# A change to a kernel

A Trainium2 kernel in raw Bass. Each change is traced through the code before it is run; then its result is given, and at the end why.

## The kernel

This version passes the check below. Parts that the changes do not touch are left out, as marked.

~~~python
from contextlib import ExitStack
import concourse.bass as bass
from concourse import mybir
ALU = mybir.AluOpType
ACT = mybir.ActivationFunctionType
AX = mybir.AxisListType
F32 = mybir.dt.float32
BF16 = mybir.dt.bfloat16
I32 = mybir.dt.int32
U32 = mybir.dt.uint32
U8 = mybir.dt.uint8
RMAX = bass.bass_isa.ReduceOp.max
# ... lines 13 to 17 left out
QT = S // P
CH = 512
QC = S // CH
H = 16
DH = D // H
# ... lines 23 to 101 left out
def project(nc, G, A, tag, srcT, nk, wq, wk, wv, bq, bk, bv, rope, mask, V):
    kt = tiles_of(nk)
    NQK = 2 * KC
    with ExitStack() as stack:
# ... lines 106 to 201 left out
        def _(act):
# ... lines 203 to 232 left out
                nc.scalar.activation(parts[:, u % 2, 0, 0:n], full[:, u % 2, 0:n], ACT.Copy).then_inc(split, 1)
                act.wait_ge(rest_done, 2 * u + 1)
                nc.scalar.activation(parts[:, u % 2, 1, 0:n], rest[:, 0:n], ACT.Copy).then_inc(split, 1)
                act.wait_ge(rest_done, 2 * u + 2)
                nc.scalar.activation(parts[:, u % 2, 2, 0:n], rest[:, 0:n], ACT.Copy).then_inc(split, 1)
            act.wait_ge(v_clear, 4)
            for t, (a, m) in enumerate(kt):
                act.wait_ge(v_formed, t + 1)
                nc.scalar.activation(V[0:m, t, :, 0:DH],
                                     vbanks[t % 2][0:m, 0:D].rearrange("p (h d) -> p h d", h=H),
                                     ACT.Copy).then_inc(v_taken, 1)
        @block.vector
        def _(dve):
            if rope:
                dve.wait_ge(loaded, n_loads * 16)
            for u, (w, oc) in enumerate(units):
                n = S if w == 0 else nk
                if rope:
                    scale = 0.25 if w == 0 else 1.0
                    for c, (a, m) in enumerate(chunks[u]):
                        at = (ends[u - 1] if u else 0) + c
                        dve.wait_ge(formed, at + 1)
                        if at:
                            dve.wait_ge(roped, at)
                        nc.vector.scalar_tensor_tensor(out=part[:, 0, 0:m], in0=banks[(2 * at) % 4][:, 0:m],
                                                       scalar=scale, in1=cos[:, a:a + m], op0=ALU.mult,
                                                       op1=ALU.mult).then_inc(r_chain, 1)
                        nc.vector.scalar_tensor_tensor(out=part[:, 1, 0:m], in0=banks[(2 * at + 1) % 4][:, 0:m],
                                                       scalar=scale, in1=sin[:, a:a + m], op0=ALU.mult,
                                                       op1=ALU.mult).then_inc(taken, 1)
                        dve.wait_ge(r_chain, at + 1)
                        dve.wait_ge(taken, at + 1)
                        nc.vector.tensor_tensor(full[:, u % 2, a:a + m], part[:, 0, 0:m], part[:, 1, 0:m],
                                                ALU.add).then_inc(roped, 1)
                dve.wait_ge(split, 3 * u + 1)
                if rope:
                    dve.wait_ge(roped, ends[u])
                nc.vector.tensor_tensor(rest[:, 0:n], full[:, u % 2, 0:n], parts[:, u % 2, 0, 0:n],
                                        ALU.subtract).then_inc(rest_done, 1)
                dve.wait_ge(split, 3 * u + 2)
                nc.vector.tensor_tensor(rest[:, 0:n], rest[:, 0:n], parts[:, u % 2, 1, 0:n],
                                        ALU.subtract).then_inc(rest_done, 1)
            dve.wait_ge(v_clear, 4)
            if mask is not None:
                dve.wait_ge(loaded, n_loads * 16)
                nc.vector.tensor_scalar(maskf[:, 0:nk], maskb[:, 0:nk], 1.0, -NEG, ALU.subtract,
                                        ALU.mult).then_inc(masked, 1)
                dve.wait_ge(masked, 1)
            nc.vector.tensor_copy(G.mask_row[:], maskf[:]).then_inc(masked, 1)
def load_head(nc, G, eng, h, nk, Kb, Qm, Qt, sem):
    slot = h & (SLOTS - 1)
    count = 0
    for j, (qp, kp) in enumerate(SPLITS):
        rows = slice(j * DH, (j + 1) * DH)
        eng.dma_start(Kb[rows, bass.ds(slot * S, nk)], G.k_parts[kp, bass.ds(h * DH, DH), 0:nk]).then_inc(sem, 16)
        count += 1
        for Q in (Qm, Qt):
            if Q is not None:
                eng.dma_start(Q[rows, bass.ds(slot * S, S)], G.q_parts[qp, bass.ds(h * DH, DH), :]).then_inc(sem, 16)
                count += 1
    return count
def attend_top(nc, G, tag, nk, V):
    kt = tiles_of(nk)
    NKT = len(kt)
    key_chunks = tiles_of(nk, CH)
    NSEG = 64
    seg_w = nk // NSEG
    segs = [(j * seg_w, seg_w if j < NSEG - 1 else nk - j * seg_w) for j in range(NSEG)]
    DEEP = 3
# ... lines 302 to 307 stand in the diff
        Qm = s.sb("q_stack_max", [ROWS, SLOTS * S], BF16)
        Qt = s.sb("q_stack_cut", [ROWS, SLOTS * S], BF16)
        score = s.sb("score", [P, 4, nk])
        cand = s.sb("cand", [P, 2, NSEG + 3, 8])
        deeps = [s.sb(f"deep{b}", [P, 9]) for b in range(2)]
        eighths = [s.sb(f"eighth{b}", [P, 1]) for b in range(2)]
        tops = [s.sb(f"top{b}", [P, 8 * ROUNDS]) for b in range(2)]
        top_full = s.sb("top_full", [P, 8 * ROUNDS])
        flag, anyflag = s.sb("flag", [P, 4]), s.sb("anyflag", [P, 4])
        stat = s.sb("stat", [P, 2 * QT])
        stat_head = s.sb("stat_head", [P, 2 * QT])
        statT = s.sb("statT", [2 * QT, P])
        stat_rest = s.sb("stat_rest", [2 * QT, P])
        stat_parts = s.sb("stat_parts", [2 * QT, 3, P], BF16)
        expd = s.sb("expd", [P, 2, CH])
        chosen = s.sb("chosen", [P, 2, CH])
        prob = s.sb("prob", [P, 2, QC, CH])
        Vh = s.sb("v_head", [P, 2, 2 * DH])
        O_out = s.sb("o_out", [P, CH])
        sA = [s.ps(f"by_query{b}", [P, CH]) for b in range(2)]
        yP = [s.ps(f"less_max{b}", [P, CH]) for b in range(2)]
        xP = [s.ps(f"less_cut_ps{b}", [P, CH]) for b in range(2)]
        O = s.ps("o_sum", [P, CH])
        turned = s.ps("turned", [P, CH])
        (ready, loaded, a_formed, a_taken, s_free, y_formed, y_taken, x_formed, x_taken, weighed, staged,
         pv_done, o_formed, o_taken, o_stored, recorded, flagged, reduced, stats_set, st_turned, st_split,
         st_loaded, chose, passed) = (s.sem(x) for x in (
             "ready", "loaded", "a_formed", "a_taken", "s_free", "y_formed", "y_taken", "x_formed",
             "x_taken", "weighed", "staged", "pv_done", "o_formed", "o_taken", "o_stored", "recorded",
             "flagged", "reduced", "stats_set", "st_turned", "st_split", "st_loaded", "chose", "passed"))
        chains = [s.sem("chain0"), s.sem("chain1")]
        full_chain, turn_chain = s.sem("full_chain"), s.sem("turn_chain")
        A_AHEAD, S_AHEAD, Y_AHEAD, X_AHEAD, W_AHEAD, PV_AHEAD, O_AHEAD = 2, 4, 2, 2, 2, 2, 1
        READY = 7
        block = stack.enter_context(nc.Block())
        def hold(eng, *events):
            for sem, n in events:
                eng.wait_ge(sem, n)
# ... lines 346 to 355 stand in the diff
                    search(ha, 0, LAG)
                products(hb, 0, 0)
                with eng.Fori(1, G4) as g:
                    for u in range(4):
# ... lines 360 to 376 stand in the diff
            def load(h):
                load_head(nc, G, sp, h, nk, Kb, Qm, Qt, loaded)
                hold(sp, (loaded, per_head * (h + 1) + SLOTS * 16))
            def stats(h):
                hold(sp, (st_split, h + 1))
                slot = h & (SLOTS - 1)
                for j in range(3):
                    row = slice(SHIFT_ROW + j, SHIFT_ROW + j + 1)
                    sp.dma_start(Qm[row, bass.ds(slot * S, S)], stat_parts[0:QT, j]).then_inc(st_loaded, 16)
                    sp.dma_start(Qt[row, bass.ds(slot * S, S)], stat_parts[QT:2 * QT, j]).then_inc(st_loaded, 16)
                hold(sp, (st_loaded, 96 * (h + 1) + 16))
            sp.sem_inc(st_loaded, 16)
            sp.wait_ge(ready, READY)
            for slot in range(SLOTS):
                sp.dma_start(Kb[MASK_ROW:MASK_ROW + 1, slot * S:(slot + 1) * S], G.mask_row[:]).then_inc(loaded, 16)
            for h in range(4):
                load(h)
                if h >= 2:
                    stats(h - 2)
            with sp.Fori(2, H - 2) as h:
                hold(sp, (o_formed, h - 1))
                load(h + 2)
                stats(h)
            stats(H - 2)
            stats(H - 1)
        @block.gpsimd
        def _(pool):
            nc.gpsimd.memset(Kb[:], 0.0).then_inc(ready, 1)
            pool.wait_ge(ready, 1)
            nc.gpsimd.memset(Kb[MASK_ROW:ROWS, :], 1.0).then_inc(ready, 1)
            pool.wait_ge(ready, 2)
            nc.gpsimd.memset(Qm[MASK_ROW:ROWS, :], 1.0).then_inc(ready, 1)
            pool.wait_ge(ready, 3)
            nc.gpsimd.memset(Qt[MASK_ROW:ROWS, :], 1.0).then_inc(ready, 1)
            pool.wait_ge(ready, 4)
            for b in range(2):
                nc.gpsimd.memset(deeps[b][:, 8:9], -3.0e38).then_inc(ready, 1)
            pool.wait_ge(ready, 6)
            nc.gpsimd.memset(O_out[:], 0.0).then_inc(ready, 1)
            pool.wait_ge(ready, READY)
            pool.sem_inc(weighed, W_AHEAD)
            def reduce(n, u):
# ... lines 419 to 425 stand in the diff
                hold(pool, (pv_done, m - 2 + 1 + PV_AHEAD))
                nc.gpsimd.tensor_copy(Vh[:, b], V[:, bass.ds(j, 1), bass.ds(h, 1), :]).then_inc(staged, 1)
                for c in range(QC):
                    hold(pool, (chose, 4 * m + c + 1), (y_taken, 4 * m + c + 1 + Y_AHEAD))
# ... lines 430 to 436 stand in the diff
                hold(pool, (pv_done, h * NKT + PV_AHEAD))
            heads(pool, search, products, turn, b_start, lambda h: None)
        @block.tensor
        def _(pe):
            pe.wait_ge(ready, READY)
            def search(h, g, u):
                if isinstance(g, int) and g == 0 and u == 0:
                    hold(pe, (loaded, 3 * len(SPLITS) * 16 * (h + 1) + SLOTS * 16))
                n = h * QT + 4 * g + u
                slot = h & (SLOTS - 1)
                for c, (a, w) in enumerate(key_chunks):
                    hold(pe, (a_taken, 4 * n + c - 2 + 1 + A_AHEAD))
                    nc.tensor.matmul(sA[c % 2][:, 0:w],
                                     Qt[0:SHIFT_ROW, bass.ds(slot * S + (4 * g + u) * P, P)],
                                     Kb[0:SHIFT_ROW, bass.ds(slot * S + a, w)],
                                     start=True, stop=True).then_inc(a_formed, 1)
            def by_key(h, j):
                m = h * NKT + j
                slot = h & (SLOTS - 1)
                for c in range(QC):
                    for Q, bank, formed, taken, ahead in ((Qm, yP, y_formed, y_taken, Y_AHEAD),
                                                          (Qt, xP, x_formed, x_taken, X_AHEAD)):
                        hold(pe, (taken, 4 * m + c - 2 + 1 + ahead))
                        nc.tensor.matmul(bank[c % 2][:], Kb[:, bass.ds(slot * S + j * P, P)],
                                         Q[:, bass.ds(slot * S + c * CH, CH)],
                                         start=True, stop=True).then_inc(formed, 1)
            def sums(h, j, b):
                m = h * NKT + j
                hold(pe, (staged, m + 1),
                     (weighed, 4 * (m + 1) + W_AHEAD))
                for c in range(QC):
                    mm = nc.tensor.matmul(O[32 * c:32 * (c + 1), :], Vh[:, b], prob[:, b, c],
                                          start=False, stop=False, skip_group_check=True)
                mm.then_inc(pv_done, 1)
            def products(h, j, b):
                by_key(h, j)
                if not (isinstance(j, int) and j == 0):
                    sums(h, j - 1, 1 - b)
            def turn(h):
                hold(pe, (stats_set, h + 1))
                nc.tensor.transpose(turned[0:2 * QT, 0:P], stat_head[:], G.ident[:]).then_inc(st_turned, 1)
            def b_start(h):
                hold(pe, (o_taken, h + O_AHEAD))
                nc.tensor.matmul(O[:], G.zerob[:, 0:P], G.zerob[:], start=True, stop=False, skip_group_check=True)
                hold(pe, (st_loaded, 96 * (h + 1) + 16))
            def b_end(h):
                sums(h, NKT - 1, (NKT - 1) % 2)
                hold(pe, (pv_done, (h + 1) * NKT + PV_AHEAD))
                pe.sem_inc(o_formed, 1)
            pe.sem_inc(pv_done, PV_AHEAD)
            heads(pe, search, products, turn, b_start, b_end)
        @block.scalar
        def _(act):
            act.sem_inc(a_taken, A_AHEAD)
            act.sem_inc(y_taken, Y_AHEAD)
            act.sem_inc(x_taken, X_AHEAD)
            act.sem_inc(o_taken, O_AHEAD)
            act.sem_inc(o_stored, 16)
            act.wait_ge(ready, READY)
            def search(h, g, u):
                n = h * QT + 4 * g + u
                hold(act, (s_free, n - 4 + 1 + S_AHEAD))
                for c, (a, w) in enumerate(key_chunks):
                    hold(act, (a_formed, 4 * n + c + 1))
                    nc.scalar.activation(score[:, u, a:a + w], sA[c % 2][:, 0:w], ACT.Copy).then_inc(a_taken, 1)
            def products(h, j, b):
                m = h * NKT + j
                for c in range(QC):
                    hold(act, (x_formed, 4 * m + c + 1),
                         (weighed, 4 * m + c - 2 + 1 + W_AHEAD))
                    nc.scalar.activation(chosen[:, c % 2], xP[c % 2][:], ACT.Relu, scale=-STEEP).then_inc(x_taken, 1)
                    hold(act, (y_formed, 4 * m + c + 1))
                    nc.scalar.activation(expd[:, c % 2], yP[c % 2][:], ACT.Exp).then_inc(y_taken, 1)
                    hold(act, (x_taken, 4 * m + c + 1 + X_AHEAD))
                    nc.scalar.activation(chosen[:, c % 2], chosen[:, c % 2], ACT.Exp, scale=-1.0).then_inc(chose, 1)
            def b_end(h):
                hold(act, (o_formed, h + 1),
                     (o_stored, 64 * h + 16))
                nc.scalar.activation(O_out[:], O[:], ACT.Copy).then_inc(o_taken, 1)
                hold(act, (o_taken, h + 1 + O_AHEAD))
                for c in range(QC):
                    act.dma_start(G.sums[bass.ds(h, 1), :, c * CH:(c + 1) * CH],
                                  O_out[32 * c:32 * (c + 1), :]).then_inc(o_stored, 16)
            heads(act, search, products, lambda h: None, lambda h: None, b_end)
            act.wait_ge(o_stored, 64 * H + 16)
        @block.vector
        def _(dve):
            dve.sem_inc(s_free, S_AHEAD)
            dve.wait_ge(ready, READY)
            def largest(values, into, count, at, between=lambda r: None):
                for r in range(2 * ROUNDS - 1):
                    some = into[:, 8 * (r // 2):8 * (r // 2) + 8]
                    between(r)
                    if at + r:
                        dve.wait_ge(count, at + r)
                    if r % 2 == 0:
                        nc.vector.max(some, values).then_inc(count, 1)
                    else:
                        nc.vector.match_replace(values, some, values, -3.0e38).then_inc(count, 1)
                return at + 2 * ROUNDS - 1
            def record(i, source, count):
# ... lines 538 to 544 stand in the diff
                steps = 2 * ROUNDS + 1
                def some_segments(r):
                    for j in range(NSEG * r // steps, NSEG * (r + 1) // steps):
                        if n is not None:
                            a, w = segs[j]
                            seg = nc.vector.max(new[:, j], score[:, u, a:a + w])
                            if j == NSEG - 1:
                                seg.then_inc(count, 1)
                if n is not None:
                    hold(dve, (a_taken, 4 * (n + 1) + A_AHEAD))
                if i1 is None:
                    for r in range(steps):
                        some_segments(r)
                    dve.wait_ge(count, 1)
                    dve.sem_inc(passed, 1)
                    return
                nc.vector.max(deep[:, 0:8], old[:, 0:NSEG, DEEP:8]).then_inc(count, 1)
                nc.vector.tensor_reduce(eighth[:], old[:, 0:NSEG, 7], AX.X, ALU.max).then_inc(count, 1)
                some_segments(0)
                if i2 is not None:
                    check(H * QT - 2 if n is None else n - 2, (u - 2) % 4, i2)
                    if h_done is not None:
                        nc.vector.tensor_copy(stat_head[:], stat[:]).then_inc(stats_set, 1)
                dve.wait_ge(count, 2)
                nc.vector.tensor_copy(old[:, NSEG:NSEG + 3, 0:3], deep[:].rearrange("p (a b) -> p a b", a=3)).then_inc(count, 1)
                dve.sem_clear(other)
                at = largest(old[:, :, 0:DEEP], top, count, 3, lambda r: some_segments(r + 1))
                if n is not None:
# ... lines 573 to 579 stand in the diff
                                        top[:, TOPK:TOPK + 1], ALU.max, ALU.is_gt).then_inc(flagged, 1)
            def check(n, u, i):
                hold(dve, (reduced, n + 1))
                found = dve.value_load(anyflag[0:1, u:u + 1].bitcast(I32), min_val=0, max_val=0x3F800000)
                with dve.If(found > 0):
                    dve.sem_clear(full_chain)
                    at = largest(score[:, u], top_full, full_chain, 0)
                    dve.wait_ge(full_chain, at)
                    record(i, top_full, full_chain)
                    dve.wait_ge(full_chain, at + 2)
                dve.sem_inc(s_free, 1)
            def split_shifts(h):
                dve.sem_clear(turn_chain)
                hold(dve, (st_turned, h + 1),
                     (st_loaded, 96 * h + 16))
                nc.vector.tensor_copy(statT[:], turned[0:2 * QT, 0:P]).then_inc(turn_chain, 1)
                dve.wait_ge(turn_chain, 1)
                nc.vector.tensor_copy(stat_parts[:, 0], statT[:]).then_inc(turn_chain, 1)
                dve.wait_ge(turn_chain, 2)
                nc.vector.tensor_tensor(stat_rest[:], statT[:], stat_parts[:, 0], ALU.subtract).then_inc(turn_chain, 1)
                dve.wait_ge(turn_chain, 3)
                nc.vector.tensor_copy(stat_parts[:, 1], stat_rest[:]).then_inc(turn_chain, 1)
                dve.wait_ge(turn_chain, 4)
                nc.vector.tensor_tensor(stat_rest[:], stat_rest[:], stat_parts[:, 1], ALU.subtract).then_inc(turn_chain, 1)
                dve.wait_ge(turn_chain, 5)
                nc.vector.tensor_copy(stat_parts[:, 2], stat_rest[:]).then_inc(st_split, 1)
                hold(dve, (st_split, h + 1))
            def group(h, g, first, prev_head):
                for u in range(4):
                    n = h * QT + 4 * g + u
                    if isinstance(g, int):
                        i1 = (u - 1) % QT if u >= 1 or not first else None
# ... lines 612 to 618 stand in the diff
            with dve.Fori(0, H - 1) as h:
# ... lines 620 to 626 stand in the diff
def finish(nc, G, A, tag, wo, bo, den_eps):
    with ExitStack() as stack:
        s = Scope(nc, stack, tag)
        w_rows, wT = s.sb("w_rows", [P, KC, D]), s.sb("wT", [P, KC, D])
        bias = s.sb("bias", [1, D])
        num, den = s.sb("num", [P, KC, S]), s.sb("den", [P, KC, S])
        banks = [s.ps(f"bank{b}", [P, CH]) for b in range(4)]
        loaded, turned, w_ready, normed, formed, added = (s.sem(x) for x in (
            "loaded", "turned", "w_ready", "normed", "formed", "added"))
        block = stack.enter_context(nc.Block())
        LOADS = (2 + 2 * H) * 16
        STEPS = KC * (3 if den_eps else 2)
        @block.sync
        def _(sp):
            sp.dma_start(w_rows[:], wo.rearrange("(c p) d -> p c d", p=P)).then_inc(loaded, 16)
            sp.dma_start(bias[:], bo).then_inc(loaded, 16)
            for h in range(H):
                c, r = divmod(h * DH, P)
                sp.dma_start(num[r:r + DH, c], G.sums[h, 0:DH]).then_inc(loaded, 16)
                sp.dma_start(den[r:r + DH, c], G.sums[h, DH:2 * DH]).then_inc(loaded, 16)
        @block.tensor
        def _(pe):
            pe.wait_ge(loaded, LOADS)
            for ic in range(KC):
                for oc in range(KC):
                    mm = nc.tensor.transpose(banks[0][:, ic * D + oc * P:ic * D + (oc + 1) * P],
                                             w_rows[:, oc, ic * P:(ic + 1) * P], G.ident[:])
            mm.then_inc(turned, 1)
            pe.wait_ge(w_ready, 1)
            pe.wait_ge(normed, STEPS)
            for t in range(QT):
                if t >= 4:
                    pe.wait_ge(added, t - 3)
                bank = banks[t % 4][:, 0:D]
                for c in range(KC):
                    nc.tensor.matmul(bank, num[:, c, t * P:(t + 1) * P], wT[:, c], start=(c == 0), stop=False)
                nc.tensor.matmul(bank, G.ones[0:1, 0:P], bias[:], start=False, stop=True).then_inc(formed, 1)
        @block.scalar
        def _(act):
            act.wait_ge(turned, 1)
            nc.scalar.activation(wT[:], banks[0][:].rearrange("p (c d) -> p c d", c=KC), ACT.Copy).then_inc(w_ready, 1)
        @block.vector
        def _(dve):
            dve.wait_ge(loaded, LOADS)
            k = 0
            for c in range(KC):
                if den_eps:
                    nc.vector.tensor_scalar(den[:, c], den[:, c], den_eps, None, ALU.add).then_inc(normed, 1)
                    k += 1
                    dve.wait_ge(normed, k)
                nc.vector.reciprocal(den[:, c], den[:, c]).then_inc(normed, 1)
                k += 1
                dve.wait_ge(normed, k)
                nc.vector.tensor_tensor(num[:, c], num[:, c], den[:, c], ALU.mult).then_inc(normed, 1)
                k += 1
            for t in range(QT):
                dve.wait_ge(formed, t + 1)
                nc.vector.tensor_tensor(G.x_tok[:, t], banks[t % 4][:, 0:D], G.x_tok[:, t], ALU.add).then_inc(added, 1)
    layer_norm(nc, G, A, tag + "n")
def layer_norm(nc, G, A, tag, out=None, affine=None):
    with ExitStack() as stack:
        s = Scope(nc, stack, tag)
        bn = s.sb("bn", [P, QT, 6])
        mv = s.sb("mv", [P, QT, 2])
        dev = s.sb("dev", [P, QT])
        eps = s.sb("eps", [P, 1])
        y_tok = s.sb("y_tok", [P, QT, D]) if affine else G.x_tok
        if affine:
# ... lines 695 to 759 left out
def attend_causal(nc, G, tag, V):
    with ExitStack() as stack:
# ... lines 762 to 776 left out
        (ready, loaded, a_formed, a_taken, y_formed, y_taken, staged, pv_done, o_formed, o_taken,
         o_stored, chain, maxed, stats_set, st_turned, st_split, st_loaded, passed) = (s.sem(x) for x in (
             "ready", "loaded", "a_formed", "a_taken", "y_formed", "y_taken", "staged", "pv_done",
             "o_formed", "o_taken", "o_stored", "chain", "maxed", "stats_set", "st_turned", "st_split",
# ... lines 781 to 785 left out
        def hold(eng, *events):
            for sem, n in events:
                eng.wait_ge(sem, n)
            if eng in (nc.vector, nc.gpsimd, nc.sync):
                eng.sem_inc(passed, 1)
# ... lines 791 to 794 left out
        def heads(eng, step, a_end=None, b_end=None):
            def level(ha, hb, L):
# ... lines 797 to 799 left out
                with eng.Fori(0, 2) as jj:
                    pair(jj)
            def head(ha, hb):
                for L in range(QC):
                    level(ha, hb, L)
                if b_end and hb is not None:
                    b_end(hb)
                if a_end and ha is not None:
                    a_end(ha)
            head(0, None)
            with eng.Fori(0, H - 1) as h:
                head(h + 1, h)
            head(None, H - 1)
        @block.sync
        def _(sp):
# ... lines 815 to 833 left out
            with sp.Fori(2, H - 2) as h:
# ... lines 835 to 837 left out
            stats(H - 2)
            stats(H - 1)
# ... lines 840 to 860 left out
        def _(pe):
# ... lines 862 to 892 left out
            def head(ha, hb):
                if ha is not None:
                    hold(pe, (loaded, 2 * len(SPLITS) * 16 * (ha + 1) + SLOTS * 16))
                if hb is not None:
                    b_start(hb)
                    hold(pe, (st_loaded, 48 * (hb + 1) + 16))
                for i in range(QT):
                    L = i // 4
                    for c in range(QC):
                        if hb is not None and L + c < QC:
                            by_key(hb, i, L + c)
                        if ha is not None and c <= L:
                            by_query(ha, i, c)
                        if hb is not None and i and c == 1:
                            sums(hb, i - 1)
                if hb is not None:
                    b_end(hb)
                if ha is not None:
                    a_end(ha)
# ... lines 912 to 914 left out
            def b_end(h):
                sums(h, QT - 1)
                hold(pe, (pv_done, (h + 1) * QT + PV_AHEAD))
                pe.sem_inc(o_formed, 1)
            def a_end(h):
                hold(pe, (stats_set, h + 1))
                nc.tensor.transpose(turned[0:32, 0:P], stat[:], G.ident[:]).then_inc(st_turned, 1)
            head(0, None)
            with pe.Fori(0, H - 1) as h:
                head(h + 1, h)
            head(None, H - 1)
        @block.scalar
        def _(act):
# ... lines 928 to 939 left out
            def b_end(h):
                hold(act, (o_formed, h + 1),
                     (o_stored, 64 * h + 16))
                nc.scalar.activation(O_out[:], O[:], ACT.Copy).then_inc(o_taken, 1)
                hold(act, (o_taken, h + 1 + O_AHEAD))
                for c in range(QC):
                    act.dma_start(G.sums[bass.ds(h, 1), :, c * CH:(c + 1) * CH],
                                  O_out[32 * c:32 * (c + 1), :]).then_inc(o_stored, 16)
            heads(act, step, b_end=b_end)
            act.wait_ge(o_stored, 64 * H + 16)
        @block.vector
        def _(dve):
# ... lines 952 to 966 left out
            def a_end(h):
                hold(dve, (maxed, (h + 1) * QT + M_AHEAD))
                dve.sem_inc(stats_set, 1)
# ... lines 970 to 1126 left out
def moe_experts(nc, G, A, M):
    HT = HID // P
    with ExitStack() as stack:
# ... lines 1130 to 1144 left out
        def hold(eng, *events):
            for sem, n in events:
                eng.wait_ge(sem, n)
            if eng in (nc.gpsimd, nc.sync):
                eng.sem_inc(passed, 1)
        def pairs(eng, body):
            with eng.Fori(0, EXPERTS // 2) as ep:
                for u in range(2):
                    with eng.Fori(0, QC // 2) as cc:
                        body(ep, u, cc, (ep * 2 + u) * (QC // 2) + cc)
        @block.sync
        def _(sp):
# ... lines 1157 to 1165 left out
            with sp.Fori(1, EXPERTS // 2) as ep:
# ... lines 1167 to 1255 left out
XI = H * XH
# ... lines 1257 to 1349 left out
def attend_wide(nc, G, V):
    kt = tiles_of(NCTX)
    NKT = len(kt)
    key_chunks = tiles_of(NCTX, CH)
    NCH = len(key_chunks)
    with ExitStack() as stack:
        s = Scope(nc, stack, "l1xc")
        k32, q32 = s.sb("k32", [XROWS, XSLOTS * NKT * P]), s.sb("q32", [XROWS, XSLOTS * S])
# ... lines 1358 to 1370 left out
        (ready, a_loaded, b_loaded, a_formed, a_taken, y_formed, y_taken, k_staged, v_staged, pv_done,
         o_formed, o_taken, o_stored, maxed, stats_set, st_turned, st_out, st_loaded, passed) = (s.sem(x) for x in (
             "ready", "a_loaded", "b_loaded", "a_formed", "a_taken", "y_formed", "y_taken", "k_staged",
             "v_staged", "pv_done", "o_formed", "o_taken", "o_stored", "maxed", "stats_set", "st_turned",
# ... lines 1375 to 1379 left out
        def hold(eng, *events):
            for sem, n in events:
                eng.wait_ge(sem, n)
            if eng in (nc.vector, nc.gpsimd, nc.sync):
                eng.sem_inc(passed, 1)
        def heads(eng, step, a_end=None, b_start=None, b_end=None):
# ... lines 1386 to 1388 left out
            start = 1 if eng is nc.tensor else 0
            def head(ha, hb):
                if b_start and hb is not None:
                    b_start(hb)
                if hb is None:
                    with eng.Fori(0, QT // 2) as g:
                        pair(ha, None, g)
                else:
                    if start:
                        pair(ha, hb, 0)
                    with eng.Fori(start, NKT // 2) as g:
                        pair(ha, hb, g)
                    pair(ha, hb, NKT // 2, last=True)
                    if ha is not None:
                        for g in range(NKT // 2 + 1, QT // 2):
                            pair(ha, None, g)
                if b_end and hb is not None:
                    b_end(hb)
                if a_end and ha is not None:
                    a_end(ha)
            head(0, None)
            with eng.Fori(0, H - 1) as h:
                head(h + 1, h)
            head(None, H - 1)
        @block.sync
        def _(sp):
# ... lines 1415 to 1424 left out
            def load_b(h):
                slot = h & (XSLOTS - 1)
                rows = bass.ds(h * XH, XH)
                sp.dma_start(k32[0:XH, bass.ds(slot * NKT * P, NCTX)], G.wide_k[rows, 0:NCTX]).then_inc(b_loaded, 16)
# ... lines 1429 to 1442 left out
            with sp.Fori(1, H - 1) as h:
                hold(sp, (stats_set, h))
# ... lines 1445 to 1448 left out
            stats(H - 1)
        @block.gpsimd
        def _(pool):
            last = NCTX - (NKT - 1) * P
            steps = [(k32[:], 0.0), (k32[X_MASK:XROWS], 1.0), (q32[X_MASK:XROWS], 1.0), (km[:], 0.0),
                     (stat[:], 0.0), (O_out[:], 0.0), (part_max[:], 0.0)]
            for slot in range(XSLOTS):
                at = slot * NKT * P
                steps += [(k32[X_MASK:X_MASK + 1, at:at + NCTX], 0.0),
                          (k32[X_MASK:X_MASK + 1, at + NCTX:at + NKT * P], NEG)]
# ... lines 1459 to 1464 left out
            def step(ha, hb, g, u):
                if hb is not None:
                    i = 2 * g + u
                    m = hb * NKT + i
# ... lines 1469 to 1472 left out
                    nc.gpsimd.tensor_copy(Kh[:, u], k32[:, bass.ds(slot * NKT * P + i * P, P)]).then_inc(k_staged, 1)
# ... lines 1474 to 1476 left out
            def b_start(h):
                hold(pool, (pv_done, h * NKT + AHEAD))
            heads(pool, step, b_start=b_start)
        @block.tensor
        def _(pe):
# ... lines 1482 to 1492 left out
            def by_key(h, g, u, c):
                m = h * NKT + 2 * g + u
# ... lines 1495 to 1509 left out
            def step(ha, hb, g, u):
                if ha is not None and u == 0:
                    hold(pe, (a_loaded, A_LOADS * (ha + 1)))
                if hb is not None:
                    if u == 0:
                        hold(pe, (st_loaded, 16 * (hb + 1) + 16))
                    m = hb * NKT + 2 * g + u
                    hold(pe, (k_staged, m + 1))
                first = isinstance(g, int) and g == 0 and u == 0
# ... lines 1519 to 1530 left out
            def b_end(h):
                for c in range(QC):
                    sums((h + 1) * NKT - 1, (NKT - 1) % 2, c)
                hold(pe, (pv_done, (h + 1) * NKT + AHEAD))
                pe.sem_inc(o_formed, 1)
            def a_end(h):
                hold(pe, (stats_set, h + 1))
                nc.tensor.transpose(turned[0:32, 0:P], stat[:], G.ident[:]).then_inc(st_turned, 1)
            heads(pe, step, a_end=a_end, b_start=b_start, b_end=b_end)
        @block.scalar
        def _(act):
# ... lines 1542 to 1545 left out
            def step(ha, hb, g, u):
                if hb is not None:
                    m = hb * NKT + 2 * g + u
# ... lines 1549 to 1552 left out
            def b_start(h):
                hold(act, (pv_done, h * NKT + AHEAD))
            def b_end(h):
                hold(act, (o_formed, h + 1), (o_stored, 128 * h + 16))
                for b in range(2):
                    nc.scalar.activation(O_out[:, b], O[b][:], ACT.Copy)
                nc.scalar.activation(O_out[:, 2], Den[:], ACT.Copy).then_inc(o_taken, 1)
                hold(act, (o_taken, h + 2))
                for c in range(QC):
                    half = (c % 2) * XH
                    act.dma_start(G.wide_sums[bass.ds(h, 1), 0:XH, c * CH:(c + 1) * CH],
                                  O_out[half:half + XH, c // 2]).then_inc(o_stored, 16)
                    act.dma_start(G.wide_sums[bass.ds(h, 1), XH:XH + 32, c * CH:(c + 1) * CH],
                                  O_out[32 * c:32 * (c + 1), 2]).then_inc(o_stored, 16)
            heads(act, step, b_start=b_start, b_end=b_end)
            act.wait_ge(o_stored, 128 * H + 16)
        @block.vector
        def _(dve):
# ... lines 1571 to 1584 left out
            def a_end(h):
                dve.sem_inc(stats_set, 1)
# ... lines 1587 to 1756 left out
def decoder(nc, A, out, stages=99):
    G = Resident()
    with ExitStack() as stack:
# ... lines 1760 to 1775 left out
        G.wide_sums = nc.dram_tensor("wide_sums", (H, XH + 32, S), F32, kind="Internal").ap()
        G.sums = nc.dram_tensor("sums", (H, 2 * DH, S), F32, kind="Internal").ap()
        load_inputs(nc, G, A)
        with ExitStack() as layer:
            V = Scope(nc, layer, "l0a").sb("v", [P, QT, H, 2 * DH])
# ... lines 1781 to 1786 left out
        if stages > 1:
            with ExitStack() as layer:
                V = Scope(nc, layer, "l0x").sb("v", [P, len(tiles_of(NCTX)), H, 2 * DH])
# ... lines 1790 to 1805 left out
        if stages > 3:
            with ExitStack() as layer:
                V = Scope(nc, layer, "l1a").sb("v", [P, QT, H, 2 * DH])
# ... lines 1809 to 1861 left out
~~~

## The check

Each version is built for the chip and then run in the instruction-level simulator with its race detector on. The run must end, and the outputs must be finite and agree with the reference within bounds. A version can fail by a data race, a semaphore race, a deadlock, NaN or inf, wrong values, a read of memory that it has not written, or a refusal by the build. The simulator fills memory that was never written with NaN and refuses most reads of bytes that still belong to an earlier tile. The race detector takes semaphore waits and drains, with what follows from them, as order. Queue order serves between TensorE's matmuls and transposes, except in the row-tile case below; on another engine it does not order a compute instruction's write after an earlier compute instruction's read, whatever the distance. It also counts as data races, when nothing orders them, two engines on one PSUM bank and 32-partition quadrant, reads included; two matmuls from different row tiles of one tiling mode into one bank and quadrant; and two Pool instructions in which different Q7 cores both read or both write the same 16 partitions, the cores being counted from each operand's start partition. A wait on an engine's compute instruction covers its earlier compute instructions. Most reads of SBUF or PSUM bytes last written under another tensor's name are refused, padding included.

## Change 1, to the kernel above

~~~diff
--- before.py
+++ after.py
@@ -302,6 +302,7 @@
     ROUNDS = TOPK // 8 + 1
     G4 = QT // 4
     LAG = 3
+    TAIL = NKT - (QT - LAG)
     with ExitStack() as stack:
         s = Scope(nc, stack, tag)
         Kb = s.sb("k_stack", [ROWS, SLOTS * S], BF16)
@@ -346,10 +347,14 @@
             if eng in (nc.vector, nc.gpsimd, nc.sync):
                 eng.sem_inc(passed, 1)
         def heads(eng, search, products, turn, b_start, b_end):
-            def head(ha, hb):
+            def head(ha, hb, before):
                 for u in range(LAG):
                     if ha is not None:
                         search(ha, 0, u)
+                    if before is not None and u < TAIL:
+                        products(before, QT - LAG + u, (QT - LAG + u) % 2)
+                if before is not None:
+                    b_end(before)
                 turn(hb)
                 b_start(hb)
                 if ha is not None:
@@ -360,17 +365,25 @@
                         if ha is not None:
                             search(ha, g, u)
                         products(hb, 4 * g + (u - LAG), (u - LAG) % 2)
-                for j in range(QT - LAG, NKT):
-                    products(hb, j, j % 2)
-                b_end(hb)
+                if not TAIL:
+                    b_end(hb)
             for u in range(4):
                 search(0, 0, u)
             with eng.Fori(1, G4) as g:
                 for u in range(4):
                     search(0, g, u)
-            with eng.Fori(0, H - 1) as h:
-                head(h + 1, h)
-            head(None, H - 1)
+            if TAIL:
+                head(1, 0, None)
+                with eng.Fori(1, H - 1) as h:
+                    head(h + 1, h, h - 1)
+                head(None, H - 1, H - 2)
+                for j in range(QT - LAG, NKT):
+                    products(H - 1, j, j % 2)
+                b_end(H - 1)
+            else:
+                with eng.Fori(0, H - 1) as h:
+                    head(h + 1, h, None)
+                head(None, H - 1, None)
         @block.sync
         def _(sp):
             per_head = 3 * len(SPLITS) * 16
@@ -419,7 +432,7 @@
                 hold(pool, (flagged, n + 1))
                 nc.gpsimd.partition_all_reduce(anyflag[:, u:u + 1], flag[:, u:u + 1], P, RMAX).then_inc(reduced, 1)
             def search(h, g, u):
-                if not (isinstance(g, int) and isinstance(h, int)) or u >= 2:
+                if not (isinstance(g, int) and isinstance(h, int) and h == 0) or u >= 2:
                     reduce(h * QT + 4 * g + u - 2, (u - 2) % 4)
             def products(h, j, b):
                 m = h * NKT + j
@@ -430,7 +443,7 @@
                     nc.gpsimd.tensor_tensor(prob[:, b, c], expd[:, c % 2], chosen[:, c % 2],
                                             ALU.mult).then_inc(weighed, 1)
             def turn(h):
-                if isinstance(h, int):
+                if isinstance(h, int) and h == H - 1:
                     reduce(H * QT - 2, 2)
                     reduce(H * QT - 1, 3)
             def b_start(h):
@@ -538,7 +551,7 @@
                 nc.vector.tensor_scalar(stat[:, bass.ds(i, 1)], source[:, 0:1], -1.0, None, ALU.mult).then_inc(count, 1)
                 nc.vector.tensor_scalar(stat[:, bass.ds(QT + i, 1)], source[:, TOPK - 1:TOPK],
                                         source[:, TOPK:TOPK + 1], -0.5, ALU.add, ALU.mult).then_inc(count, 1)
-            def tile(n, u, i1, i2, h_done):
+            def tile(n, u, i1, i2, h_done, h_turned):
                 new, old = cand[:, u % 2], cand[:, (u - 1) % 2]
                 count, other = chains[u % 2], chains[(u + 1) % 2]
                 deep, eighth, top = (x[(u - 1) % 2] for x in (deeps, eighths, tops))
@@ -573,7 +586,9 @@
                     some_segments(steps - 1)
                     at += 1
                 if h_done is not None:
-                    split_shifts(h_done)
+                    hold(dve, (stats_set, h_done + 1))
+                if h_turned is not None:
+                    split_shifts(h_turned)
                 dve.wait_ge(count, at)
                 record(i1, top, recorded)
                 nc.vector.tensor_scalar(flag[:, (u - 1) % 4:(u - 1) % 4 + 1], eighth[:], deep[:, 7:8],
@@ -612,7 +627,7 @@
                         i2 = (u - 2) % QT if u >= 2 or not first else None
                     else:
                         i1, i2 = 4 * g + (u - 1), 4 * g + (u - 2)
-                    tile(n, u, i1, i2, prev_head if u == 1 else None)
+                    tile(n, u, i1, i2, prev_head if u == 1 else None, prev_head if u == 2 else None)
             group(0, 0, True, None)
             with dve.Fori(1, G4) as g:
                 group(0, g, False, None)
@@ -620,7 +635,7 @@
                 group(h + 1, 0, False, h)
                 with dve.Fori(1, G4) as g:
                     group(h + 1, g, False, None)
-            tile(None, 0, QT - 1, QT - 2, None)
+            tile(None, 0, QT - 1, QT - 2, None, None)
             check(H * QT - 1, 3, QT - 1)
             nc.vector.tensor_copy(stat_head[:], stat[:]).then_inc(stats_set, 1)
             split_shifts(H - 1)
~~~

### Trace

1. Hunks in order.
 - `TAIL = NKT - (QT - LAG)`: a Python integer, no buffer.
 - `heads.head` gains `before`: products 13.. of the earlier head and its `b_end` move into the next head's first three searches. This touches yP, xP, O, prob, Vh, `pv_done`, `weighed`, `o_formed`, `o_taken`.
 - Driver: for TAIL nonzero, head(1,0,None), Fori(1,H-1), head(None,H-1,H-2), then a last tail.
 - Pool `search`: skips only when h is the int 0. Pool `turn`: reduces only when h is the int H-1.
 - DVE `tile`: `h_turned` added; `split_shifts` moves from u=1 to u=2, and a `stats_set` hold stands at u=1.
 - `group` and the final `tile` call: new argument.

2. Trip counts. The code uses `4 * m + c` with c over QC, so QC=4, S=2048, QT=16, G4=4. The unchanged part gives products j=0 and then, for g=1..3, j=4g+u-3 = 1..12. With NKT=16, TAIL=3 and the moved j are 13, 14, 15 with b=1,0,1, the same as `j % 2`. With NKT=13, TAIL=0: `before` is None everywhere and `b_end(hb)` stays in the head. The value of NCTX is on no printed line; both values give each j once. The order of m stays monotone: 13, 14, 15 of h-1, then 0 of h. Every count such as `4 * m + c + 1` therefore keeps its sequence.

3. Are heads all ended once? First trip: head(1,0,None) runs 0..12 of head 0. Fori h=1 runs head(2,1,0), which finishes head 0; a middle h=5 finishes head 4; h=H-2=14 finishes head 13. head(None,15,14) finishes 14, and the closing lines finish 15. H=16, all covered.

4. Pool reductions. head(1,0,None) now passes int h=1, which the old condition would have skipped at u=0,1. The new one, `and h == 0`, reduces tiles 14 and 15 there. `turn(0)` is also an int call; `h == H - 1` keeps it from reducing early. In head(None,15,14) `turn(15)` reduces tiles 254 and 255, after products 13..15 of head 14. Each reduction occurs once, in order.

5. Could the interleaving form a cycle? Take head(h+1,h,h-1) and name head h+1's tiles 0..3, earlier ones -1, -2.
 - Pool search 0 reduces -2, flagged in DVE tile -1. Search 1 reduces -1, flagged in DVE tile 0. Search 2 reduces 0, flagged at the end of DVE tile 1.
 - Pool products(h-1,15) follow search 2, so they need DVE tile 1 to end.
 - PE `turn(h)` follows b_end(h-1), whose `pv_done` hold needs Pool products 15.
 - Had `split_shifts` remained in tile 1, it would wait on `st_turned`, hence on Pool products 15, hence on tile 1's own flag: a cycle. It now sits in tile 2.
 - DVE tile 2 first needs a_taken of search 2 (PE and ACT issue it before products 15) and `reduced` for tile 0 (Pool search 2, before products 15). Its `st_turned` wait then needs only products 15 and `stats_set`, set in tile 1. Tile 2's own flag is wanted by Pool search 3, after b_start. No cycle.

6. ACT's side. Search u holds `n - 4 + 1 + S_AHEAD`, so search 2 needs the check of tile -2, which DVE tile 0 makes; search 1 needs tile -3, checked in tile -1; search 3 needs tile -1, checked in tile 1. ACT `b_end(h-1)` waits `o_formed`, given before PE's turn. PE `b_start(h)` holds `o_taken` at h+1, met by the initial 1 plus copies of heads 0..h-1; ACT reaches the last without needing `turn`. Closed.

7. SP. Iteration h holds `o_formed` h-1 and loads h+2, then `stats(h)`. The o_formed of head h-2 now comes in head(h,h-1,h-2). Search(h+1) needs load(h+1), made at iteration h-1, which asks only o_formed h-2. For h=2, o_formed 1 comes in head(2,1,0), needing load(2) and stats(0), both static. stats(1) needs `st_split` 2, from DVE tile 2 of head 2; its turn(1) follows b_end(0), and stats(1) is static after load(3). All advance.

8. Does load(h+2) overwrite operands still read by the delayed tail? Four heads are loaded unguarded, so at least four slots exist. With four, h+2 shares a slot with h-2, whose last by_key and sums are covered by `hold(pe, (pv_done, (h + 1) * NKT + PV_AHEAD))` before `o_formed`. The tail of h-1 uses another slot. stats(h) writes columns of slot h, while the tail reads those of h-1.

9. `stat` as a write after a read. In tile 1, `tensor_copy(stat_head, stat)` reads all of `stat`; `record(0, ...)` then writes column 0. The earlier order came through `st_turned`. Moving the split would leave the pair unordered, since queue order does not serve on DVE; `hold(dve, (stats_set, h_done + 1))` stands before `record` and supplies it. The copy itself reads record(15) after `reduced` from `flagged`, behind that record.

10. `stat_head`, `turned`, `stat_parts`. The next copy into stat_head comes a head later, after DVE waited on `st_turned`. The next transpose needs the next `stats_set`, which follows the `turned` read since split_shifts ends on `st_split`. `stat_parts` rewrites hold `96 * h + 16`, stats(h-1) stored. `sem_clear(turn_chain)` keeps its old neighbours' order: the prior split ended with `st_split`.

11. O and Vh. O's zeroing matmul waits o_taken; the tail sums of h-1 precede it on TensorE and ACT's read follows `o_formed`. The Trainium skill states that two engines on one PSUM bank and quadrant collide; these two waits keep them apart. Vh writes hold `m - 2 + 1 + PV_AHEAD`, and the next head's first write follows Pool's `b_start` hold on all of h-1. O_out reuse holds `64 * h + 16`, with h=0 giving 16, the initial increment.

12. The end. DVE's closing tile checks 254 and 255, supplied by Pool turn(15), which only needs products of head 14; those need nothing from the closing tile. split_shifts(15) waits PE turn(15), then stats(15) releases PE b_start(15). The final tail needs no DVE. Operands are slices already used, with static or register indices; no new memory.

13. Weighing: no fault found. The riskiest access is `record` writing `stat` in tile 1 beside the stat_head copy, closed by the new `stats_set` hold; the riskiest wait is st_turned, closed by its move to tile 2. The forecast is a pass, with residual doubt from the omitted lines.

Verdict before the run: it passes the check (chance of passing: 90 in 100).

### Result

The version passed the check.

## Why change 1 passed

A near version deadlocked:

~~~text
DeadlockException: Deadlock detected!
simulate(): machine quiescent with 7 timeline(s) still parked — deadlock:
  Core 0: PE waits for PL, PL waits for DVE, DVE waits for PE.
  The program has branches, so an instruction said to be still to come may never run.
  Core 0: PE is stuck at I-23679 (FusedRegOps, just before kernel.py:481): l1ac_staged (Sem110) is 15 and must be >= 16. PL I-12753 (TensorCopy, kernel.py:440) adds 1 on each pass of its loop, and PL is stuck in that loop at I-12841; 18 more instructions would add to it.
[cut]
~~~

From that version to this one:

~~~diff
--- before.py
+++ after.py
@@ -552,5 +552,5 @@
                 nc.vector.tensor_scalar(stat[:, bass.ds(QT + i, 1)], source[:, TOPK - 1:TOPK],
                                         source[:, TOPK:TOPK + 1], -0.5, ALU.add, ALU.mult).then_inc(count, 1)
-            def tile(n, u, i1, i2, h_done):
+            def tile(n, u, i1, i2, h_done, h_turned):
                 new, old = cand[:, u % 2], cand[:, (u - 1) % 2]
                 count, other = chains[u % 2], chains[(u + 1) % 2]
@@ -587,5 +587,7 @@
                     at += 1
                 if h_done is not None:
-                    split_shifts(h_done)
+                    hold(dve, (stats_set, h_done + 1))
+                if h_turned is not None:
+                    split_shifts(h_turned)
                 dve.wait_ge(count, at)
                 record(i1, top, recorded)
@@ -626,5 +628,5 @@
                     else:
                         i1, i2 = 4 * g + (u - 1), 4 * g + (u - 2)
-                    tile(n, u, i1, i2, prev_head if u == 1 else None)
+                    tile(n, u, i1, i2, prev_head if u == 1 else None, prev_head if u == 2 else None)
             group(0, 0, True, None)
             with dve.Fori(1, G4) as g:
@@ -634,5 +636,5 @@
                 with dve.Fori(1, G4) as g:
                     group(h + 1, g, False, None)
-            tile(None, 0, QT - 1, QT - 2, None)
+            tile(None, 0, QT - 1, QT - 2, None, None)
             check(H * QT - 1, 3, QT - 1)
             nc.vector.tensor_copy(stat_head[:], stat[:]).then_inc(stats_set, 1)
~~~

The delicate place is where DVE waits for PE's transpose. The change puts products 13 to 15 of the earlier head and its `b_end` ahead of `turn(hb)`. On Pool, product 15 also follows the third search, which reduces the new head's tile 0, and that flag is the last instruction of DVE tile 1.

The near version called `split_shifts(h_done)` inside tile 1, before that flag. DVE then waits on `st_turned`, PE waits in `sums`, and Pool waits on DVE: the cycle in the message. `l1ac_staged` at 15 against 16 fits m = 15, the last key tile of head 0 if NKT is 16. The part of the message shown does not name DVE's or Pool's awaited semaphores; likely they are `st_turned` and `flagged`.

Passing `prev_head if u == 2` moves the split to tile 2, after tile 1's flag. The rule comes from the code: each engine issues its stream in order, so no wait may stand before the increment it depends on.

The move also takes the `st_turned` wait from between the `stat_head` copy's read of `stat` and the write by `record(i1, top, recorded)`. `dve.wait_ge(count, at)` still stands between them, on DVE compute instructions issued after the copy, and by the check a wait on an engine's compute instruction covers its earlier compute instructions. `hold(dve, (stats_set, h_done + 1))` states that order a second time; a version without it was not run.

On a chip. No chip run of this version is shown, and a pass in the simulator leaves that open.

The trace in hindsight. The forecast was right. Step 5 decided it: it described the cycle through tile 1's flag that the near version's message shows. Step 9 is false in "Moving the split would leave the pair unordered", and step 13 repeats it: `dve.wait_ge(count, at)`, which stands before `record`, waits on DVE instructions later than the copy and so covers it.

Step 12 is false in "closing tile checks 254 and 255": that tile checks H*QT-2 = 254 alone, and the separate `check(H * QT - 1, 3, QT - 1)` takes 255, after the tile has flagged it. It is also false in "only needs products of head 14": the two reduces of `turn(15)` also wait on `flagged`, from DVE's tile 255 and from the closing tile. The conclusion there stands.

Step 2 left NKT open because its inputs are not printed, and step 8 inferred the slot count from the unguarded loads. The pass settles the residual doubt about left-out lines for the simulator only. The near message's count of 16 supports NKT = 16 in that block.

To carry over. When work of an earlier head is interleaved into the next head's stages on several engines, follow each wait through every engine to the flag it needs and check that the flag precedes the wait. When a wait moves later, check which write after a read it used to order.
